# A change to a kernel

A Trainium2 kernel in raw Bass. Each change is traced through the code before it is run; then its result is given, and at the end why.

## The inputs

From the reference program:

~~~python
kernel_name = 'mk_early_fusion_embed_d1_tok_img768_r4_3b362c'
~~~

The reference program's inputs, by name, type and shape:

~~~text
x: float32 [8, 3, 128, 128]
x_txt: int32 [8, 128]
itok_BS_0_4999: int32 [8, 128]
mask_BS_i0_1: int32 [8, 128]
pos_BS: int32 [8, 128]
L0_tok_patch_w: float32 [192, 3, 16, 16]
L0_tok_patch_b: float32 [192]
L0_tok_ln_g: float32 [192]
L0_tok_ln_b: float32 [192]
L0_tok_qkv_w: float32 [192, 576]
L0_tok_qkv_b: float32 [576]
L0_tok_proj_w: float32 [192, 192]
L0_tok_proj_b: float32 [192]
L0_tok_ff1_w: float32 [192, 768]
L0_tok_ff1_b: float32 [768]
L0_tok_ff2_w: float32 [768, 192]
L0_tok_ff2_b: float32 [192]
L0_txt_word_table: float32 [30522, 192]
L0_txt_domain_table: float32 [1250, 128]
L0_txt_pos_table: float32 [128, 192]
L0_txt_type_table: float32 [2, 192]
L0_txt_proj_w: float32 [192, 128]
L0_txt_proj_b: float32 [192]
L0_txt_ln_gamma: float32 [192]
L0_txt_ln_beta: float32 [192]
L0_attn_ln1_g: float32 [192]
L0_attn_ln1_b: float32 [192]
L0_attn_attn_qkv_w: float32 [192, 576]
L0_attn_attn_qkv_b: float32 [576]
L0_attn_attn_proj_w: float32 [192, 192]
L0_attn_attn_proj_b: float32 [192]
L0_attn_ssm_qkv_w: float32 [192, 576]
L0_attn_ssm_qkv_b: float32 [576]
L0_attn_ssm_out_w: float32 [192, 192]
L0_attn_ssm_out_b: float32 [192]
L0_attn_ssm_ln_g: float32 [192]
L0_attn_ssm_ln_b: float32 [192]
L0_attn_out_w: float32 [192, 192]
L0_attn_out_b: float32 [192]
L0_attn_mlp_w1: float32 [192, 768]
L0_attn_mlp_b1: float32 [768]
L0_attn_mlp_w2: float32 [768, 192]
L0_attn_mlp_b2: float32 [192]
L0_attn_lnm_g: float32 [192]
L0_attn_lnm_b: float32 [192]
L0_ffn_gate_w: float32 [16, 192]
L0_ffn_shared_wg: float32 [2, 192, 768]
L0_ffn_shared_wu: float32 [2, 192, 768]
L0_ffn_shared_wd: float32 [2, 768, 192]
L0_ffn_wg: float32 [16, 192, 768]
L0_ffn_wu: float32 [16, 192, 768]
L0_ffn_wd: float32 [16, 768, 192]
~~~

## The kernel

This version passes the check below. Parts that the changes do not touch are left out, as marked.

~~~python
import numpy as np
import concourse.bass as bass
from concourse import mybir
from contextlib import ExitStack
F32 = mybir.dt.float32
I32 = mybir.dt.int32
U32 = mybir.dt.uint32
ALU = mybir.AluOpType
ACT = mybir.ActivationFunctionType
AX = mybir.AxisListType
B = 8
IMG = 64
TXT = 128
L = IMG + TXT
D = 192
DM = 128
DR = D - DM
REST = (slice(DR, DM), slice(0, DR))
FF = 768
FM = FF // 128
NH, DH = 12, 16
HG = NH // 4
NI = B * IMG
IT = NI // 128
PAIRS = B // 2
PT = 2 * L
TP = PT // 128
NT = PAIRS * TP
# ... lines 29 to 37 left out
HS = 32
UNITS = 6
GROUPS = PAIRS * HG
# ... lines 41 to 46 stand in the diff
DOWN_BANKS = (7, 5, 6)
CHUNKS = ((0, 0), (1, 0), (0, 1), (1, 1), (0, 2), (1, 2))
EARLY = 4
COLS = {}
_c = 0
for _name, _n in [("tok_ln_g", 2), ("tok_ln_b", 2), ("tok_ff1_b", FM), ("tok_ff2_b", 2), ("tok_q_b", HG),
                  ("tok_k_b", HG), ("tok_v_b", 2), ("tok_proj_b", 2), ("ln1_g", 2), ("ln1_b", 2), ("q_b", 3), ("k_b", 3),
                  ("attn_proj_b", 2), ("ssm_ln_g", 2), ("ssm_ln_b", 2),
                  ("lnm_g", 2), ("lnm_b", 2), ("mlp_b1", FM), ("iota", 1), ("kind", 1)]:
    COLS[_name] = _c
    _c += _n
NCOL = _c
# ... lines 59 to 64 left out
def build(nc, a, out):
    ctx = ExitStack()
    with ctx:
# ... lines 68 to 73 left out
        cols = sb("cols", [128, NCOL])
# ... lines 75 to 104 left out
        X = sb("X", [128, 2, NTOK])
        chosen = sb("chosen", [128, TOPK, NT, E_R])
        weight = sb("weight", [128, TOPK, NT])
        earlier = sb("earlier", [128, 128])
# ... lines 109 to 119 left out
        PS = ctx.enter_context(nc.psum_tensor("PS", [128, 8, 512], F32))
# ... lines 121 to 123 left out
        ld_txt = sem("ld_txt")
# ... lines 125 to 143 left out
        S = {n: sem(n) for n in names}
        scr = ExitStack()
        def tb(name, shape, dt=F32):
            return scr.enter_context(nc.sbuf_tensor(name, shape, dt))
        w_tff1 = tb("w_tff1", [128, 3, 3, 128])
        w_tff2 = tb("w_tff2", [128, FM, D])
        w_tproj = tb("w_tproj", [128, 3, 128])
# ... lines 151 to 153 left out
        y1T = tb("y1T", [128, 2, NI])
        words = tb("words", [128, B, D])
        aTA = tb("aTA", [128, 2, NI])
        ptA = tb("ptA", [128, HP, 128])
        w_patch = tb("w_patch", [128, FM, D])
# ... lines 159 to 170 stand in the diff
        pe_tab = tb("pe_tab", [128, 2, IMG])
        gam_txt = tb("gam_txt", [128, D])
        bet_txt = tb("bet_txt", [128, D])
        tq = tb("tq", [128, HG, NI])
        tk = tb("tk", [128, HG, NI])
        pA = tb("pA", [128, 2, NH, IMG])
        zA = tb("zA", [128, IT, D])
        oA = tb("oA", [128, IT, D])
        tv = tb("tv", [128, B, HP, DH + 1])
        mxA = tb("mxA", [128, NH])
        rcA = tb("rcA", [128, NH])
        pb2 = tb("pb2", [128, 2])
        ids = tb("ids", [128, 2, B], I32)
# ... lines 184 to 220 left out
        before = tb3("before", [128, NT, E_R])
# ... lines 222 to 245 left out
        def col(name, i=0, n=128):
            return cols[0:n, COLS[name] + i:COLS[name] + i + 1]
        def row(name, n=D):
            return rows[0:1, ROWS[name]:ROWS[name] + n]
        def values_at(p, s, kind, lo=0, hi=128, n=DH, count=1):
# ... lines 251 to 259 left out
        def head_rows(g, r, linear):
            first = (32 * (r // 2) if not linear else 64 + 32 * (r // 2)) if g == 2 else 64 * g + 32 * (r // 2)
# ... lines 262 to 275 left out
        def in_order(tile):
            def outer(eng, first, last):
                for i in range(first):
                    tile(i, i // 2, i % 2)
                rounds = (RT - first - last) // 2
                with eng.Fori(0, rounds) as r:
                    for k in range(2):
                        i = first + k
                        tile(r * 2 + i, r + i // 2, i % 2)
                for i in range(first + 2 * rounds, RT):
# ... lines 286 to 289 left out
        def _(sp):
            for dst, name in ((w_patch, "w_patch"), (patches, "patches")):
                sp.dma_start(dst[:, :, :], a[name]).then_inc(ld_patch, 16)
# ... lines 293 to 300 stand in the diff
            for dst, name in ((pe_tab, "pe_tab"), (w_tff2, "w_tff2"), (w_tv, "w_tv"), (w_tproj, "w_tproj")):
                sp.dma_start(dst[:, :, :], a[name]).then_inc(ld_tok, 16)
            sp.dma_start(b_ff2[:, :], a["b_ff2"]).then_inc(ld_tok, 16)
            for dst, name in ((w_qk, "w_qk"), (w_m1, "w_m1")):
                sp.dma_start(dst[:, :, :, :], a[name]).then_inc(ld_attn, 16)
            for dst, name in ((w_v, "w_v"), (w_so, "w_so"), (w_out, "w_out"), (w_pt, "w_pt"),
                              (w_m2, "w_m2"), (w_gate, "w_gate"), (rank, "rank")):
                sp.dma_start(dst[:, :, :], a[name]).then_inc(ld_attn, 16)
            for dst, name in ((causal, "causal"), (keep, "keep"), (parity, "parity"), (b_v, "b_v"), (b_so, "b_so"), (b_m2, "b_m2")):
# ... lines 310 to 316 stand in the diff
            sp.wait_ge(set_up, 3)
            sp.dma_start(x_slots.rearrange("(i p) d -> p i d", p=128),
                         zeros[:, :].rearrange("p (o d) -> p o d", o=1).broadcast_to([128, RT, D])).then_inc(S["zeroed"], 16)
            def load_weights(i, at, j):
                e = sp.value_load(expert[0:1, at], min_val=0, max_val=E_R - 1)
                sp.dma_start(w_rgu[:, j, :, :], a["wgu"][bass.ds(e, 1)].rearrange("o p c n -> p (o c) n")).then_inc(S[f"r_w{j}"], 16)
            sp.wait_ge(S["d_slot"], 2)
            for i in range(2):
                load_weights(i, slice(i, i + 1), i)
            sp.wait_ge(S["scattered"], 16 * TOPK * NT)
            def load(i, n, j):
                static = isinstance(i, int)
                at = slice(i, i + 1) if static else bass.ds(i, 1)
                if not static or i >= 2:
                    sp.wait_ge(S["r_xT"], i - 1)
                sp.dma_start(xs[:, j:j + 1, :], x_tiles[at].rearrange("o p d -> p o d")).then_inc(S[f"r_x{j}"], 16)
                if not static or i >= 2:
                    sp.wait_ge(S["r_u"], i - 1)
                    load_weights(i, at, j)
            in_order(load)(sp, 2, 1)
            for i in range(NT):
                sp.wait_ge(S["o_done"], i + 1)
                p, t = divmod(i, TP)
                if t == 0:
                    for k in range(2):
                        sp.dma_start(out[2 * p + k, 0:IMG, :], acc[IMG * k:IMG * k + IMG, i, :]).then_inc(stored, 16)
                else:
                    sp.dma_start(out[2 * p + t - 1, IMG:L, :], acc[:, i, :]).then_inc(stored, 16)
            sp.wait_ge(stored, 16 * 2 * B)
        @block.gpsimd
        def _(pool):
# ... lines 348 to 353 left out
            pool.memset(tv[:, :, :, DH:DH + 1], 1.0).then_inc(set_up, 1)
            def fetch(dst, table, j):
                for b in range(B):
                    pool.indirect_dma_start(dst[:, b, :], None, a[table],
# ... lines 358 to 365 left out
            def text_gain(b):
                pool.wait_ge(S["t_z"], b + 1)
# ... lines 368 to 374 stand in the diff
                if b >= 1:
                    text_gain(b - 1)
            text_gain(B - 1)
            pool.wait_ge(S["t_pm"], 4)
            pool.memset(va[:, :, DH:DH + 1], 1.0)
            pool.memset(va[:, :, DH + 1:HS], 0.0).then_inc(set_up, 1)
            pool.memset(sm[:, :, :], NEG).then_inc(set_up, 1)
            pool.memset(pb[:, :, :, SQ:PT], 0.0)
            for y, eps in enumerate((0.0, 1e-4)):
                ins = pool.memset(eps_sum[:, 12 * y:12 * y + 12], eps)
            ins.then_inc(set_up, 1)
            def norm_power(n, k, tiles):
                pool.wait_ge(S[f"p_ve{k}"], n + 1)
                pool.tensor_tensor(rs_in[:, tiles], ve_in[:, tiles], minus_half[:, 0:1].broadcast_to([128, tiles.stop - tiles.start]),
# ... lines 389 to 400 left out
            def phi(p, k):
                at = 4 * p + k + 1
                chunk = 1 + k // 2
                half = slice(0, 128) if k < 2 else slice(DR, 128)
# ... lines 405 to 414 left out
                if k % 2:
                    pool.tensor_tensor(km[half, chunk, :], km[half, chunk, :], e, ALU.add).then_inc(S["phi"], 1)
                else:
                    pool.tensor_tensor(rt[half, :], rt[half, :], e, ALU.add).then_inc(S["phi_s"], 1)
                    pool.wait_ge(S["phi_s"], 2 * p + k // 2 + 1)
                    for odd in range(2):
                        ins = pool.tensor_tensor(qm[half, odd, chunk, :], rt[half, :],
                                                 parity[half, 2 + odd:3 + odd].broadcast_to([n, PT]), ALU.mult)
                    ins.then_inc(S["phi"], 1)
# ... lines 424 to 430 left out
            for q in range(PAIRS + 1):
# ... lines 432 to 444 left out
                if q == 0:
                    pool.wait_ge(S["p_z"], B + IT)
# ... lines 447 to 490 left out
        def _(act):
# ... lines 492 to 494 left out
            for k in range(2):
                act.wait_ge(S["t_dT"], k + 1)
                act.activation(domT[:, 4 * k:4 * k + 4, :], PS[:, 6 + k, :].rearrange("p (b t) -> p b t", b=4), ACT.Copy).then_inc(S["t_dc"], 1)
            def gelu_tanh(base):
                for m in range(FM):
                    bank = m % 4 if base == 0 else 2 + m % 4
                    act.wait_ge(S["a_ff1"], base + m + 1)
                    act.activation(h1T[:, m, :], PS[:, bank, :], ACT.Gelu_apprx_tanh, bias=col("tok_ff1_b", m)
                                   ).then_inc(S["a_h"], 1)
            gelu_tanh(0)
            act.wait_ge(S["a_ff2"], 2)
            act.activation(y1T[:, 1, :], PS[:, 5, :], ACT.Identity, bias=col("tok_ff2_b", 1)).then_inc(S["a_y"], 1)
            for g in range(HG):
# ... lines 508 to 516 stand in the diff
                               ACT.Copy).then_inc(S["a_at"], 1)
            for i in range(IT):
                act.wait_ge(S["a_sub"], i + 1)
# ... lines 520 to 523 left out
                act.activation(ptA[:, :, :].rearrange("p h q -> p (h q)"),
                               PS[:, 4:6, :].rearrange("p a b -> p (a b)")[:, 0:HP * 128], ACT.Copy).then_inc(S["a_ptc"], 1)
# ... lines 526 to 529 left out
            def text_out(n):
                act.wait_ge(S["p_zT"], n + 1)
                for c in range(2):
                    seqs = X[:, c, :].rearrange("p (b s) -> p b s", s=L)
# ... lines 534 to 551 stand in the diff
                               scale=parity[rows, 0:1]).then_inc(S["q_even"], 1)
            def keys_out(chunk, bank, rows):
                act.activation(km[rows, chunk, :], PS[rows, bank, 0:PT], ACT.Identity, bias=cols[rows, COLS["k_b"] + chunk:COLS["k_b"] + chunk + 1]
                               ).then_inc(S["k_out"], 1)
            def exponents(p, k, bank, rows):
                c = COLS["q_b" if k % 2 == 0 else "k_b"] + 1 + k // 2
# ... lines 558 to 561 left out
                act.activation(ee[rows, k % 2, :], PS[rows, bank, 0:PT], ACT.Exp, bias=cols[rows, c:c + 1]).then_inc(S["phi_e"], 1)
            def project_out(p, k, banks):
                a, b = banks
# ... lines 565 to 576 left out
            def weights_out(u, hh):
# ... lines 578 to 580 left out
                act.activation(pts[:, hh, :], PS[:, 2, 0:PT], ACT.Copy).then_inc(S["pT_out"], 1)
# ... lines 582 to 588 left out
            def group_out(G, y):
# ... lines 590 to 592 left out
                act.activation(o_raw[:, y, :], PS[:, 3 + y, 0:PT], ACT.Copy).then_inc(S[("o_soft", "o_lin")[y]], 1)
            def attention_out(p):
# ... lines 595 to 598 left out
                act.activation(aoX[:, 1, :], flat[:, 0:2 * PT], ACT.Copy).then_inc(S["aT_out"], 1)
                act.activation(aoX[:, 0, 0:PT], flat[:, 2 * PT:3 * PT], ACT.Copy).then_inc(S["aT_out"], 1)
                act.activation(mix[DR:128, :], flat[DR:128, 3 * PT:4 * PT], ACT.Copy).then_inc(S["aT_out"], 1)
            def linear_turned(p):
                act.wait_ge(S["z1_mm"], p + 1)
                act.activation(zX[:, 1, :], PS[:, 7, 0:PT], ACT.Copy).then_inc(S["z1_out"], 1)
                act.activation(mix[0:DR, :], PS[0:DR, 6, 0:PT], ACT.Copy).then_inc(S["z1_out"], 1)
# ... lines 606 to 610 left out
            def gelu(p):
                for m in range(FM):
# ... lines 613 to 615 left out
                    act.activation(hT[:, m, :], PS[:, UP_BANKS[m], 0:PT], ACT.Gelu, bias=col("mlp_b1", m)).then_inc(S["up_out"], 1)
            def inputs_turned(p):
                act.wait_ge(S["c_x3T"], p + 1)
                act.activation(X[:, :, PT * p:PT * p + PT], PS[:, 6:8, 0:PT], ACT.Copy).then_inc(S["c_x3s"], 1)
            def step(q, j):
# ... lines 621 to 624 left out
                if j == 1 and q == 0:
                    act.wait_ge(S["fold_mm"], 2)
                    act.activation(w_po[:, 0, :], PS[:, 5, 0:D], ACT.Copy).then_inc(S["fold_a"], 1)
                    act.activation(w_po[DR:128, 2, :], PS[DR:128, 6, 0:D], ACT.Copy).then_inc(S["fold_a"], 1)
# ... lines 629 to 656 left out
                elif j == 5:
                    inputs_turned(p)
            act.wait_ge(set_up, 6)
# ... lines 660 to 665 stand in the diff
            def silu(first, last):
                for n in range(first, last + 1):
                    act.wait_ge(S["e_up"], n + 1)
# ... lines 669 to 671 left out
            def silu_loop(first, rounds):
                with act.Fori(0, rounds) as r:
                    for k in range(2):
                        act.wait_ge(S["e_up"], r * 2 + (first + k + 1))
                        act.wait_ge(S["e_gu"], r * 2 + (first + k - 1))
                        act.activation(sg[:, (first + k) % 2, :], PS[:, (first + k) % 2, :], ACT.Silu).then_inc(S["e_sg"], 1)
            def table_of(function, place):
                act.activation(carrier_a[:, place:place + 1], minus_half[:, 0:1], function)
# ... lines 680 to 708 left out
            def results_out(i, n, j):
# ... lines 710 to 712 left out
                act.activation(ys[:, j, :], PS[:, 4 + j, 0:D], ACT.Copy).then_inc(S["r_ye"], 1)
# ... lines 714 to 729 left out
        def _(dve):
# ... lines 731 to 733 left out
            def link(ins, alone=False):
                links[0] += 1
                ins.then_inc(vs, 1)
                dve.wait_ge(vs, links[1] + links[0])
                if alone:
                    carry()
# ... lines 740 to 744 left out
            dve.tensor_scalar(phi_b[:, :], cols[:, COLS["q_b"]:COLS["q_b"] + 6], 1e-4, None, ALU.add)
# ... lines 746 to 748 left out
            for i in range(IT):
                dve.wait_ge(S["a_rs"], i + 1)
                dve.tensor_scalar(zA[:, i, :], PS[:, i, 0:D], mv[:, i, 0:1], rs[:, i:i + 1], ALU.subtract, ALU.mult
                                  ).then_inc(S["a_z"], 1)
            dve.wait_ge(ld_tok, 7 * 16)
# ... lines 754 to 769 stand in the diff
                    dve.wait_ge(gathered[2 + b // 4], 64)
                dve.tensor_tensor(words[:, b, :], PS[:, 6 + b // 2 % 2, D * (b % 2):D * (b % 2) + D], words[:, b, :], ALU.add
                                  ).then_inc(S["t_rd"], 1)
                dve.wait_ge(S["t_rd"], b + 1)
                statistics(words[:, b, :], b, 1e-12, stT[:, :], mvT, veT).then_inc(S["t_ve"], 1)
            def text_norm(b):
# ... lines 776 to 797 stand in the diff
                link(dve.reduce_max(mxA[:, :].rearrange("p (r g) -> p r g", r=4), sc, AX.X))
                if i >= 2:
                    dve.wait_ge(S["a_pT"], i - 1)
                dve.tensor_tensor(pA[:, i % 2, :, :].rearrange("p (r g) k -> p r g k", r=4), sc,
                                  mxA[:, :].rearrange("p (r g o) -> p r g o", r=4, o=1).broadcast_to([128, 4, HG, IMG]),
# ... lines 803 to 805 left out
            def z_in(t):
                return zA[:, t, :] if t < IT else words[:, t - IT, :]
            def norm_statistics(src, tiles, done):
                for t in tiles:
                    ins = dve.bn_stats(st_in[:, t, :], src(t))
                link(ins, True)
                for t in tiles:
                    ins = dve.bn_aggr(mv_in[:, t, :], st_in[:, t, :])
                link(ins)
                at = slice(tiles[0], tiles[-1] + 1)
                dve.tensor_scalar(ve_in[:, at], mv_in[:, at, 1], 1e-5, None, ALU.add).then_inc(S[done], 1)
            def norm_apply(src, dst, tiles, n, ready, done):
                dve.wait_ge(S[ready], n + 1)
                for t in tiles:
                    dve.tensor_scalar(dst(t), src(t), mv_in[:, t, 0:1], rs_in[:, t:t + 1], ALU.subtract, ALU.mult
                                      ).then_inc(S[done], 1)
            def in_h(t):
                return h_sb[:, t, :]
            def in_acc(t):
# ... lines 825 to 846 stand in the diff
                    dve.wait_ge(S["a_on"], i)
                rc = rcA[:, :].rearrange("p (a k o) -> p a k o", a=2, o=1)
                link(dve.reciprocal(rc, o[:, :, :, DH:DH + 1]))
                dve.tensor_tensor(oA[:, i, :].rearrange("p (a k e) -> p a k e", a=2, e=DH), o[:, :, :, 0:DH],
                                  rc.broadcast_to([128, 2, HP, DH]), ALU.mult).then_inc(S["a_on"], 1)
            dve.wait_ge(S["a_pb"], 3)
            for c in range(2):
# ... lines 854 to 859 stand in the diff
                    k = (i * VB + kind_of) * NH
                    dve.memset(va[at:at + 1, k:k + NH, DH:DH + 1], n)
                k = (i * VB + V2T) * NH
                dve.memset(va[0:CH, k:k + NH, 0:DH + 1], 0.0)
            dve.wait_ge(ld_attn, 15 * 16)
            link(dve.tensor_scalar(q_be[:, :], cols[:, COLS["q_b"]:COLS["q_b"] + 3], parity[:, 0:1], None, ALU.mult))
            dve.tensor_tensor(const_b[:, :], cols[:, COLS["attn_proj_b"]:COLS["attn_proj_b"] + 2],
                              cols[:, COLS["ssm_ln_b"]:COLS["ssm_ln_b"] + 2], ALU.add).then_inc(S["set_b"], 1)
            dve.wait_ge(S["set_b"], 1)
            dve.tensor_copy(const_all[:, :, :], const_b[:, :].rearrange("p (c o) -> p c o", o=1).broadcast_to([128, 2, 128]))
            dve.tensor_scalar(w_po[:, 1, :], w_out[:, 1, :], col("ssm_ln_g", 1), None, ALU.mult)
            dve.tensor_scalar(w_po[0:DR, 2, :], w_out[0:DR, 2, :], col("ssm_ln_g", 0, DR), None, ALU.mult).then_inc(S["set_b"], 1)
# ... lines 872 to 893 left out
            def phi_linear(p, k, bank, rows):
                c = 1 + k // 2 + 3 * (k % 2)
                dst = km[rows, 1 + k // 2, :] if k % 2 else rt[rows, :]
                if k % 2 == 0 and 4 * p + k >= 2:
                    dve.wait_ge(S["phi"], 4 * p + k - 1)
                dve.tensor_scalar(dst, PS[rows, bank, 0:PT], phi_b[rows, c:c + 1], 1e-4, ALU.add, ALU.max).then_inc(S["phi_r"], 1)
# ... lines 900 to 923 left out
            def statistics_of(src, done):
                for t in range(TP):
                    ins = dve.bn_stats(st[:, t, :], src(t))
                link(ins, True)
                for t in range(TP):
                    ins = dve.bn_aggr(mv[:, t, :], st[:, t, :])
                link(ins)
                dve.tensor_scalar(ve[:, 0:TP], mv[:, 0:TP, 1], 1e-5, None, ALU.add).then_inc(S[done], 1)
            def normalised(src, dst, p, ready, done):
                dve.wait_ge(S[ready], p + 1)
                for t in range(TP):
                    dve.tensor_scalar(dst(t), src(t), mv[:, t, 0:1], rs[:, t:t + 1], ALU.subtract, ALU.mult).then_inc(S[done], 1)
# ... lines 936 to 939 left out
            def in_acc(p):
# ... lines 941 to 1089 left out
            for k in range(TOPK):
                top, first, hot = r1[:, 2 + k, :], r1[:, 0, :], chosen[:, k, :, :]
# ... lines 1092 to 1111 left out
            for t in range(NT):
                dst = before[:, t + 1, :] if t + 1 < NT else count[:, :]
# ... lines 1114 to 1146 left out
            def add_routed(s, done=None):
                dve.wait_ge(S[f"fetched{s}"], 16 * TOPK * 4)
                for k in range(TOPK):
                    for t in range(4 * s, 4 * s + 4):
                        ins = dve.scalar_tensor_tensor(acc[:, t, :], yg[k][:, t, :], weight[:, k, t:t + 1], acc[:, t, :],
                                                       ALU.mult, ALU.add)
                        if k == TOPK - 1 and done is not None:
                            ins.then_inc(S[done], 1)
# ... lines 1155 to 1168 left out
        def _(pe):
            def accumulate(dst, pairs):
                for k, (lhs, rhs) in enumerate(pairs):
                    mm = pe.matmul(dst, lhs, rhs, start=(k == 0), stop=(k == len(pairs) - 1))
                return mm
            def turn_split(low, high, src):
                pe.transpose(low, src[:, 0:DM], ident[:, :])
                return pe.transpose(high, src[:, DR:D], ident[:, :])
# ... lines 1177 to 1181 left out
            for i in range(IT):
                accumulate(PS[:, i, 0:D], [(patches[:, j, 128 * i:128 * i + 128], w_patch[:, j, :]) for j in range(FM)]
# ... lines 1184 to 1189 left out
            for i in range(IT):
                pe.wait_ge(S["a_z"], i + 1)
                at = slice(128 * i, 128 * i + 128)
                turn_split(PS[:, 4, at], PS[:, 5, at], zA[:, i, :]).then_inc(S["a_zT"], 1)
# ... lines 1194 to 1201 stand in the diff
                    mm = accumulate(PS[:, 6 + k % 2, D * (b % 2):D * (b % 2) + D],
                                    [(domT[:, b, :], w_txt[:, :]), (place_hot[:, b, :], w_pos[:, :]), (kind_hot[:, b, :], w_kind[:, :])])
                mm.then_inc(S["t_pm"], 1)
            def in_pairs(w, k, x, a, b, done):
                pe.matmul(PS[:, a, :], w[:, k, 0, :], x[:, 0, :], start=True, stop=False, skip_group_check=True)
                pe.matmul(PS[:, b, :], w[:, k, 1, :], x[:, 1, :], start=True, stop=False, skip_group_check=True)
                pe.matmul(PS[:, a, :], w[DR:128, k, 2, :], x[DR:128, 1, :], start=False, stop=True, skip_group_check=True
                          ).then_inc(S[done], 1)
                pe.matmul(PS[:, b, :], w[0:DR, k, 2, :], x[0:DR, 0, :], start=False, stop=True, skip_group_check=True
                          ).then_inc(S[done], 1)
            def tok_up(src, base, bank0):
                for k in range(3):
# ... lines 1214 to 1224 stand in the diff
                    mm = pe.matmul(PS[:, 4 + c, :], w_tff2[:, m, DR * c:DR * c + 128], h1T[:, m, :], start=(m == 0), stop=(m == FM - 1),
# ... lines 1226 to 1233 stand in the diff
                    pe.wait_ge(S["a_q"], 1)
# ... lines 1235 to 1254 stand in the diff
                for w in range(2):
                    at = 128 * i + IMG * w
                    for r in range(4):
                        for g in range(HG):
                            mm = pe.matmul(PS[IMG * w:IMG * w + IMG, r, IMG * g:IMG * g + IMG],
                                           tq[32 * r:32 * r + DH, g, at:at + IMG], tk[32 * r:32 * r + DH, g, at:at + IMG],
                                           start=True, stop=True)
                mm.then_inc(S["a_s"], 1)
            def img_turn_outputs(i):
                pe.wait_ge(S["a_on"], i + 1)
                turn_split(PS[:, 7, 256:384], PS[:, 7, 384:512], oA[:, i, :]).then_inc(S["a_oT"], 1)
# ... lines 1266 to 1271 stand in the diff
                if i + 1 < IT:
                    img_scores(i + 1)
                pe.wait_ge(S["a_exp"], i + 1)
                if i >= 1:
                    pe.wait_ge(S["a_ptc"], i)
                for k in range(HP):
                    mm = pe.transpose(PS[:, 4 + k // 4, 128 * (k % 4):128 * (k % 4) + 128],
                                      pA[:, i % 2, 2 * k:2 * k + 2, :].rearrange("p h k -> p (h k)"), ident[:, :])
                mm.then_inc(S["a_pT"], 1)
# ... lines 1281 to 1286 stand in the diff
                        for half in range(2):
                            keys = slice(64 * half, 64 * half + 64)
                            mm = pe.matmul(PS[IMG * w:IMG * w + IMG, 6 + half, (DH + 1) * k:(DH + 1) * (k + 1)],
                                           ptA[keys, k, IMG * w:IMG * w + IMG], tv[keys, 2 * i + w, k, :], start=True, stop=True)
# ... lines 1291 to 1293 left out
            for c in range(2):
                pe.matmul(PS[:, 2 + c, :], w_tproj[:, c, :], aTA[:, c, :], start=True, stop=False, skip_group_check=True)
            for c, rows_c in enumerate(REST):
                pe.matmul(PS[:, 2 + c, :], w_tproj[rows_c, 2, :], aTA[rows_c, 1 - c, :], start=False, stop=True, skip_group_check=True
                          ).then_inc(S["a_pj"], 1)
            def turn_text(n):
                pe.wait_ge(S["p_z"], 4 * n + 4)
                if n >= 1:
                    pe.wait_ge(S["p_xn"], n)
                for b in range(4 * n, 4 * n + 4):
# ... lines 1304 to 1313 stand in the diff
                at = slice(128 * i, 128 * i + 128)
                for m in range(FM):
                    if i == 0:
                        pe.wait_ge(S["a_h"], FM + m + 1)
                    pe.matmul(PS[:, 6 + i % 2, 0:D], h1T[:, m, at], w_tff2[:, m, :], start=(m == 0), stop=False, skip_group_check=True)
# ... lines 1319 to 1330 stand in the diff
                pe.matmul(PS[:, a, 0:PT], w_qk[:, k, 0, :], X[:, 0, at], start=True, stop=False, skip_group_check=True)
                pe.matmul(PS[:, b, 0:PT], w_qk[:, k, 1, :], X[:, 1, at], start=True, stop=False, skip_group_check=True)
                pe.matmul(PS[:, a, 0:PT], w_qk[DR:128, k, 2, :], X[DR:128, 1, at], start=False, stop=True, skip_group_check=True
                          ).then_inc(S["pj_mm"], 1)
                pe.matmul(PS[:, b, 0:PT], w_qk[0:DR, k, 2, :], X[0:DR, 0, at], start=False, stop=True, skip_group_check=True
                          ).then_inc(S["pj_mm"], 1)
            def project_values(p, s, banks):
                a, b = banks
                first = PT * p + L * s
                head, tail = slice(first, first + 128), slice(first + CH, first + L)
                pe.matmul(PS[:, a, 0:2 * D], X[:, 0, head], w_v[:, 0, :], start=True, stop=False, skip_group_check=True)
                pe.matmul(PS[:, b, 0:2 * D], X[:, 1, tail], w_v[:, 1, :], start=True, stop=False, skip_group_check=True)
                pe.matmul(PS[:, a, 0:2 * D], X[DR:128, 1, head], w_v[DR:128, 2, :], start=False, stop=True, skip_group_check=True
                          ).then_inc(S["v_mm"], 1)
                pe.matmul(PS[:, b, 0:2 * D], X[0:DR, 0, tail], w_v[0:DR, 2, :], start=False, stop=True, skip_group_check=True
# ... lines 1346 to 1356 left out
            def scores(q, j):
                g, odd = divmod(j, 2)
                first = PT * q
# ... lines 1360 to 1373 left out
            def linear_scores(q, j):
                g, s = divmod(j, 2)
                first = L * s
# ... lines 1377 to 1454 left out
            def state_out(p):
# ... lines 1456 to 1458 left out
                for t in range(TP):
                    rows = (slice(DR, 128), slice(0, DR))[t % 2]
                    mm = pe.matmul(PS[:, 5 + t, 0:D], half_of(x, 1 - t % 2, t)[rows, :], w_so[rows, 2, :], start=False, stop=True,
                                   skip_group_check=True)
# ... lines 1463 to 1495 left out
            def fold():
                pe.wait_ge(S["set_b"], 2)
                for n, (bank, lo, k) in enumerate(((5, 0, slice(0, 128)), (6, DR, slice(128, D)))):
                    pe.matmul(PS[lo:128, bank, 0:D], w_pt[:, 0, k], w_out[:, 0, :], start=True, stop=False, skip_group_check=True)
                    pe.matmul(PS[lo:128, bank, 0:D], w_pt[DR:128, 1, k], w_out[DR:128, 2, :], start=False, stop=True,
                              skip_group_check=True).then_inc(S["fold_mm"], 1)
# ... lines 1502 to 1594 left out
            def step(q, j):
# ... lines 1596 to 1619 left out
                third_filler(q, j)
                G = 3 * q + j // 2 - 1
                if j % 2 == 0 and 0 <= G < GROUPS:
# ... lines 1623 to 1632 stand in the diff
            pe.wait_ge(S["phi_r"], 2)
            for q in range(PAIRS):
                for j in range(UNITS):
                    step(q, j)
            def up_units(first, last):
                for n in range(first, last + 1):
# ... lines 1639 to 1708 left out
            def turn_tokens(n, j):
                pe.wait_ge(S[f"r_x{j}"], n * 16 + 16)
                turn_split(PS[:, 6 + j, 0:128], PS[:, 6 + j, 128:256], xs[:, j, :]).then_inc(S["r_xT"], 1)
# ... lines 1712 to 1718 left out
            def up(i, n, j):
# ... lines 1720 to 1722 left out
                def dst(k, m):
                    return PS[:, 2 * k + m // 4, 128 * (m % 4):128 * (m % 4) + 128]
                for k, read in enumerate(("r_sg", "r_h")):
                    if not static or i >= 1:
                        pe.wait_ge(S[read], i)
                    for m in range(FM):
                        pe.matmul(dst(k, m), w_rgu[:, j, k, 128 * m:128 * m + 128], xt[:, j, k, :], start=(m % 4 == 0), stop=False,
                                  skip_group_check=True)
# ... lines 1731 to 1747 left out
def layout(i):
# ... lines 1749 to 1765 left out
    def both(v):
        return np.stack([v[0:DM], v[DR:]], 1)
# ... lines 1768 to 1775 left out
    tqkv, tb = i["L0_tok_qkv_w"], i["L0_tok_qkv_b"]
# ... lines 1777 to 1779 left out
    a["w_tv"] = np.ascontiguousarray(both(turned(tqkv[:, 2 * D:])))
    proj = np.ascontiguousarray(turned(i["L0_tok_proj_w"].T).T)
    a["w_tproj"] = np.ascontiguousarray(pairs(np.stack([proj[:, 0:DM], proj[:, DR:]], 1))[:, 0])
# ... lines 1783 to 1789 stand in the diff
    w1, b1 = i["L0_attn_attn_qkv_w"], i["L0_attn_attn_qkv_b"]
    w2, b2 = i["L0_attn_ssm_qkv_w"], i["L0_attn_ssm_qkv_b"]
    parts = [w[:, k * D:k * D + D] for w in (w1, w2) for k in (0, 1)]
    q, k, q2, k2 = parts
    a["w_qk"] = pairs(np.stack([q[:, 0:DM], k[:, 0:DM], q2[:, 0:DM], k2[:, 0:DM], np.concatenate([q[:, DM:], q2[:, DM:]], 1),
                                np.concatenate([k[:, DM:], k2[:, DM:]], 1)], 1))
    a["w_v"] = halves(np.concatenate([w1[:, 2 * D:], w2[:, 2 * D:]], 1))
    a["w_so"], a["w_out"] = halves(i["L0_attn_ssm_out_w"]), halves(i["L0_attn_out_w"])
    a["w_pt"] = np.ascontiguousarray(halves(np.ascontiguousarray(i["L0_attn_attn_proj_w"].T))[:, 0:3:2])
    a["w_m1"] = pairs(i["L0_attn_mlp_w1"].reshape(D, FM, 128))
    a["w_m2"] = chunks(i["L0_attn_mlp_w2"], 128)
    a["b_v"] = shared_rows(np.concatenate([b1[2 * D:], b2[2 * D:]]))
    a["b_so"], a["b_m2"] = shared_rows(i["L0_attn_ssm_out_b"]), shared_rows(i["L0_attn_mlp_b2"])
    gate = i["L0_ffn_gate_w"].T
    a["w_gate"] = np.ascontiguousarray(np.stack([gate[0:DM], gate[DR:]], 1))
    v = {"tok_ff1_b": (i["L0_tok_ff1_b"], 128), "tok_q_b": (spread(tb[0:D]).reshape(-1), 128),
         "tok_k_b": (spread(tb[D:2 * D]).reshape(-1), 128), "mlp_b1": (i["L0_attn_mlp_b1"], 128)}
    v = {n: vec(*x) for n, x in v.items()}
# ... lines 1808 to 1814 stand in the diff
        x, y = b1[k * D:k * D + D], b2[k * D:k * D + D]
        v[n] = np.stack([x[0:DM], y[0:DM], np.concatenate([x[DM:], y[DM:]])], 1)
    a["cols"] = np.ascontiguousarray(np.concatenate([v[n] for n in COLS], 1))
    r = {"patch_b": i["L0_tok_patch_b"], "out_b": i["L0_attn_out_b"]}
    a["rows"] = np.concatenate([r[n] for n in ROWS])[None]
    a["word_table"], a["domain_table"] = i["L0_txt_word_table"], i["L0_txt_domain_table"]
    a["ids"] = np.ascontiguousarray(np.stack([i["itok_BS_0_4999"].T, i["x_txt"].T], 1))
    for n, g, u in (("wgu", "wg", "wu"), ("shared_gu", "shared_wg", "shared_wu")):
        g, u = i["L0_ffn_" + g], i["L0_ffn_" + u]
        a[n] = np.ascontiguousarray(np.stack([g[:, 0:DM], u[:, DR:], np.concatenate([u[:, 0:DR], g[:, DM:]], 1)], 2))
    for n in ("wd", "shared_wd"):
        a[n] = np.ascontiguousarray(i["L0_ffn_" + n].reshape(-1, FM, 128, D).transpose(0, 2, 1, 3))
    a["ident"] = np.eye(128, dtype=f)
    a["earlier"] = np.triu(np.ones((128, 128), f), 1)
    a["steps"] = np.ascontiguousarray(np.broadcast_to(np.arange(NT, dtype=f) * f(128), (128, NT)))
    even = (np.arange(128) // DH % 2 == 0).astype(f)
    a["parity"] = np.ascontiguousarray(np.stack([even * f(DH ** -0.5), (1 - even) * f(DH ** -0.5), even, 1 - even], 1))
# ... lines 1832 to 1855 left out
~~~

## The check

Each version is built for the chip and then run in the instruction-level simulator with its race detector on. The run must end, and the outputs must be finite and agree with the reference within bounds. A version can fail by a data race, a semaphore race, a deadlock, NaN or inf, wrong values, a read of memory that it has not written, or a refusal by the build. The simulator fills memory that was never written with NaN and refuses most reads of bytes that still belong to an earlier tile.

## Change 1, to the kernel above

~~~diff
--- before.py
+++ after.py
@@ -41,6 +41,7 @@
 HP = NH // 2
 TURNED_HEADS = [4 * (k % HG) + k // HG for k in list(range(0, NH, 2)) + list(range(1, NH, 2))]
 WARM = 18
+VB0 = 4 * HP * DH
 VA, V2A, VT, V2T, VI = range(5)
 VB = 5
 UP_BANKS = (5, 6, 7, 5, 6, 7)
@@ -159,12 +160,13 @@
         patches = tb("patches", [128, FM, NI])
         place = tb("place", [128, B * TXT], I32)
         place_hot = tb("place_hot", [128, B, TXT])
-        kind = tb("kind", [3, B * TXT], I32)
-        kind_hot = tb("kind_hot", [3, B, TXT])
+        kind = tb("kind", [2, B * TXT], I32)
+        kind_hot = tb("kind_hot", [2, B, TXT])
         dom = tb("dom", [128, B, 128])
         w_txt = tb("w_txt", [128, D])
         w_pos = tb("w_pos", [128, D])
-        w_kind = tb("w_kind", [3, D])
+        w_kind = tb("w_kind", [2, D])
+        b_kind = tb("b_kind", [2, D])
         domT = tb("domT", [128, B, 128])
         w_tqk = tb("w_tqk", [128, HG, 3, 128])
         w_tv = tb("w_tv", [128, 2, D])
@@ -293,8 +295,8 @@
             for dst, name in ((ident, "ident"), (cols, "cols"), (rows, "rows")):
                 sp.dma_start(dst[:, :], a[name]).then_inc(ld_const, 16)
             sp.dma_start(place[:, :], a["place"].broadcast_to([128, B * TXT])).then_inc(ld_txt, 16)
-            sp.dma_start(kind[:, :], a["kind"].broadcast_to([3, B * TXT])).then_inc(ld_txt, 16)
-            for dst, name in ((w_txt, "w_txt"), (w_pos, "w_pos"), (w_kind, "w_kind"), (gam_txt, "gam_txt"), (bet_txt, "bet_txt")):
+            sp.dma_start(kind[:, :], a["kind"].broadcast_to([2, B * TXT])).then_inc(ld_txt, 16)
+            for dst, name in ((w_txt, "w_txt"), (w_pos, "w_pos"), (w_kind, "w_kind"), (b_kind, "b_kind"), (gam_txt, "gam_txt"), (bet_txt, "bet_txt")):
                 sp.dma_start(dst[:, :], a[name]).then_inc(ld_txt, 16)
             sp.dma_start(w_tff1[:, :, :, :], a["w_tff1"]).then_inc(ld_tok, 16)
             sp.dma_start(w_tqk[:, :, :, :], a["w_tqk"]).then_inc(ld_tok, 16)
@@ -310,7 +312,7 @@
                 sp.dma_start(dst[:, :], a[name]).then_inc(ld_attn, 16)
             for dst, name in ((earlier, "earlier"), (steps, "steps"), (tile_no, "tile_no")):
                 sp.dma_start(dst[:, :], a[name]).then_inc(ld_moe, 16)
-            sp.wait_ge(S["p_zT"], 2 + IT)
+            sp.wait_ge(S["p_zT"], 4)
             for e in range(E_S):
                 sp.dma_start(w_sgu[:, e, :, :], a["shared_gu"][e]).then_inc(ld_moe, 16)
                 sp.dma_start(w_sdn[:, e, :, :], a["shared_wd"][e]).then_inc(ld_moe, 16)
@@ -368,7 +370,7 @@
                 pool.tensor_tensor(words[:, b, :], words[:, b, :], gam_txt[:, :], ALU.mult).then_inc(S["t_g"], 1)
                 pool.wait_ge(S["t_g"], b + 1)
                 pool.tensor_tensor(h_sb[:, IT + b, :], words[:, b, :], bet_txt[:, :], ALU.add).then_inc(S["h_txt"], 1)
-            pool.wait_ge(ld_txt, 7 * 16)
+            pool.wait_ge(ld_txt, 8 * 16)
             for b in range(B):
                 pool.wait_ge(S["t_ve"], b + 1)
                 pool.tensor_tensor(rsT[:, b:b + 1], veT[:, b:b + 1], minus_half[:, 0:1], ALU.pow).then_inc(S["t_rs"], 1)
@@ -508,9 +510,10 @@
                 act.wait_ge(S["a_mm"], 2 * g + 2)
                 act.activation(tk[:, g, :], PS[:, (2 * g) % 4 + 1, :], ACT.Identity, bias=col("tok_k_b", g)).then_inc(S["a_k"], 1)
             act.activation(carrier_a[:, 14:15], minus_half[:, 0:1], ACT.Exp)
-            act.wait_ge(S["a_vmm"], 1)
-            act.activation(tv[:, 0:4, :, 0:DH], PS[:, 6, 0:4 * 96].rearrange("p (w k e) -> p w k e", w=4, e=DH), ACT.Copy
-                           ).then_inc(S["a_v"], 1)
+            for k in range(2):
+                act.wait_ge(S["a_vmm"], k + 1)
+                act.activation(tv[:, 4 * k:4 * k + 4, :, 0:DH], PS[:, 4 + k, 0:VB0].rearrange("p (w k e) -> p w k e", w=4, e=DH), ACT.Copy
+                               ).then_inc(S["a_v"], 1)
             def outputs_out(i):
                 act.wait_ge(S["a_oT"], i + 1)
                 act.activation(aTA[:, :, 128 * i:128 * i + 128], PS[:, 7, 256:512].rearrange("p (c t) -> p c t", c=2),
@@ -534,18 +537,17 @@
                     ins = act.activation(seqs[:, 4 * n:4 * n + 4, IMG:L], PS[:, c, :].rearrange("p (b s) -> p b s", b=4),
                                          ACT.Identity, bias=col("ln1_b", c), scale=col("ln1_g", c))
                 ins.then_inc(S["p_xn"], 1)
-            def images_out(i):
-                act.wait_ge(S["p_zT"], 2 + i + 1)
+            def images_out(i, n, banks):
+                act.wait_ge(S["p_zT"], 2 + min(i, 1) + 1)
                 for c in range(2):
                     seqs = X[:, c, :].rearrange("p (b s) -> p b s", s=L)
-                    ins = act.activation(seqs[:, 2 * i:2 * i + 2, 0:IMG], PS[:, 2 * (i % 2) + c, 0:128].rearrange("p (b s) -> p b s", b=2),
+                    ins = act.activation(seqs[:, 2 * i:2 * i + 2 * n, 0:IMG], PS[:, banks[c], 0:128 * n].rearrange("p (b s) -> p b s", s=IMG),
                                          ACT.Identity, bias=col("ln1_b", c), scale=col("ln1_g", c))
                 ins.then_inc(S["p_xn"], 1)
+            gelu_tanh(FM)
             text_out(0)
-            gelu_tanh(FM)
             text_out(1)
-            for i in range(IT):
-                images_out(i)
+            images_out(0, 1, (0, 1))
             def even_queries(p, chunk, bank, rows):
                 act.wait_ge(S["q_odd"], 2 * p + chunk // 2 + 1)
                 act.activation(qm[rows, 0, chunk, :], PS[rows, bank, 0:PT], ACT.Identity, bias=q_be[rows, chunk:chunk + 1],
@@ -660,6 +662,7 @@
             act.wait_ge(S["set_b"], 1)
             project_out(0, 0, (5, 6))
             project_out(0, 1, (3, 4))
+            images_out(1, 3, (2, 7))
             for q in range(PAIRS):
                 for j in range(UNITS):
                     step(q, j)
@@ -754,16 +757,15 @@
             for c in range(2):
                 ins = dve.tensor_scalar(pe_tab[:, c, :], pe_tab[:, c, :], col("tok_ln_b", c), None, ALU.add)
             link(ins)
+            dve.wait_ge(ld_txt, 8 * 16)
+            dve.tensor_scalar(place_hot[:, :, :].rearrange("p b t -> p (b t)"), place[:, :], col("iota"), None, ALU.is_equal)
+            dve.tensor_scalar(kind_hot[:, :, :].rearrange("p b t -> p (b t)"), kind[:, :], col("kind", 0, 2), None, ALU.is_equal)
+            dve.tensor_tensor(w_kind[:, :], w_kind[:, :], b_kind[:, :], ALU.add).then_inc(S["t_hot"], 1)
             dve.wait_ge(S["a_zT"], IT)
             for c in range(2):
                 dve.scalar_tensor_tensor(xT[:, c, :].rearrange("p (b s) -> p b s", s=IMG),
                                          PS[:, 4 + c, :].rearrange("p (b s) -> p b s", s=IMG), col("tok_ln_g", c),
                                          pe_tab[:, c:c + 1, :].broadcast_to([128, B, IMG]), ALU.mult, ALU.add).then_inc(S["a_x"], 1)
-            dve.wait_ge(ld_txt, 7 * 16)
-            dve.tensor_scalar(place_hot[:, :, :].rearrange("p b t -> p (b t)"), place[:, :], col("iota"), None, ALU.is_equal
-                              ).then_inc(S["t_hot"], 1)
-            link(dve.tensor_scalar(kind_hot[:, :, :].rearrange("p b t -> p (b t)"), kind[:, :], col("kind", 0, 3), None, ALU.is_equal))
-            dve.memset(kind_hot[0:1, :, :], 1.0).then_inc(S["t_hot"], 1)
             def text_sum(b):
                 if b % 2 == 0:
                     dve.wait_ge(S["t_pm"], b // 2 + 1)
@@ -776,22 +778,23 @@
                 dve.wait_ge(S["t_rs"], b + 1)
                 dve.tensor_scalar(words[:, b, :], words[:, b, :], mvT[:, b, 0:1], rsT[:, b:b + 1], ALU.subtract, ALU.mult
                                   ).then_inc(S["t_z"], 1)
-            for b in range(4):
-                text_sum(b)
+            def text_sums(*seqs):
+                for b in seqs:
+                    text_sum(b)
+            def text_norms(*seqs):
+                for b in seqs:
+                    text_norm(b)
+            text_sums(0, 1)
             dve.wait_ge(S["a_ff2"], 1)
             dve.tensor_scalar(y1T[:, 0, :], PS[:, 4, :], col("tok_ff2_b", 0), None, ALU.add).then_inc(S["a_y"], 1)
-            for b in range(4):
-                text_norm(b)
+            text_sums(2, 3)
+            text_norms(0, 1)
             for g in range(HG):
                 dve.wait_ge(S["a_mm"], 2 * g + 1)
                 dve.tensor_scalar(tq[:, g, :], PS[:, (2 * g) % 4, :], col("tok_q_b", g), DH ** -0.5, ALU.add, ALU.mult
                                   ).then_inc(S["a_q"], 1)
-            for b in range(4, B):
-                text_sum(b)
-            dve.wait_ge(S["a_vmm"], 2)
-            dve.tensor_copy(tv[:, 4:8, :, 0:DH], PS[:, 7, 0:4 * 96].rearrange("p (w k e) -> p w k e", w=4, e=DH)).then_inc(S["a_v"], 1)
-            for b in range(4, B):
-                text_norm(b)
+            text_sums(4, 5)
+            text_norms(2, 3)
             def less_maximum(i):
                 dve.wait_ge(S["a_s"], i + 1)
                 sc = PS[:, 0:4, 0:HG * IMG].rearrange("p r (g k) -> p r g k", k=IMG)
@@ -825,22 +828,23 @@
                 return acc[:, tile_of(t), :]
             text_tiles = range(IT, IT + B)
             less_maximum(0)
+            text_sums(6, 7)
             dve.wait_ge(S["a_pb"], 2)
-            dve.tensor_tensor(pb2[:, :], PS[:, 4:6, HP * 128 - 512], cols[:, COLS["tok_proj_b"]:COLS["tok_proj_b"] + 2], ALU.add
+            dve.tensor_tensor(pb2[:, :], PS[:, 4:6, VB0], cols[:, COLS["tok_proj_b"]:COLS["tok_proj_b"] + 2], ALU.add
                               ).then_inc(S["a_pb"], 1)
             for i in range(IT):
                 if i + 1 < IT:
                     dve.wait_ge(S["a_sub"], i + 1)
                     less_maximum(i + 1)
                 if i == 0:
+                    text_norms(4, 5, 6, 7)
+                elif i == 1:
                     dve.wait_ge(S["h_txt"], B)
                     norm_statistics(in_h, text_tiles, "p_ve1")
-                elif i == 1:
+                elif i == 2:
                     norm_apply(in_h, in_acc, text_tiles, 0, "p_rs1", "p_x")
                     dve.wait_ge(S["p_x"], B)
                     norm_statistics(in_acc, text_tiles, "p_ve2")
-                elif i == 2:
-                    norm_apply(in_acc, z_in, text_tiles, 0, "p_rs2", "p_z")
                 dve.wait_ge(S["a_o"], i + 1)
                 o = PS[:, 6:8, 0:HP * (DH + 1)].rearrange("p a (k e) -> p a k e", e=DH + 1)
                 if i >= 1:
@@ -854,6 +858,7 @@
                 dve.wait_ge(S["a_pj"], c + 1)
                 dve.scalar_tensor_tensor(y1T[:, c, :], PS[:, 2 + c, :], pb2[:, c:c + 1], xT[:, c, :],
                                          ALU.add, ALU.add).then_inc(S["a_x1"], 1)
+            norm_apply(in_acc, z_in, text_tiles, 0, "p_rs2", "p_z")
             dve.wait_ge(set_up, 6)
             for i in range(4):
                 for kind_of, at, n in ((VA, 0, 1.0 + CH), (VT, 0, 1.0 + CH), (VI, CH, 2.0 * CH)):
@@ -1194,8 +1199,8 @@
             def text_terms(k):
                 if k < 2:
                     pe.wait_ge(S["t_dc"], k + 1)
-                    pe.wait_ge(S["t_hot"], 2)
-                    pe.wait_ge(ld_txt, 7 * 16)
+                    pe.wait_ge(S["t_hot"], 1)
+                    pe.wait_ge(ld_txt, 8 * 16)
                 else:
                     pe.wait_ge(S["t_rd"], 2 * k - 2)
                 for b in (2 * k, 2 * k + 1):
@@ -1214,11 +1219,10 @@
                     if k == 2:
                         pe.wait_ge(S["a_h"], base + 2)
                     in_pairs(w_tff1, k, src, bank0 + 2 * k % 4, bank0 + 2 * k % 4 + 1, "a_ff1")
+            text_terms(0)
             pe.wait_ge(ld_tok, 7 * 16)
             pe.wait_ge(S["a_x"], 2)
             tok_up(xT, 0, 0)
-            text_terms(0)
-            text_terms(1)
             for m in range(FM):
                 pe.wait_ge(S["a_h"], m + 1)
                 for c in range(2):
@@ -1226,8 +1230,7 @@
                                    skip_group_check=True)
                     if m == FM - 1:
                         mm.then_inc(S["a_ff2"], 1)
-            text_terms(2)
-            text_terms(3)
+            text_terms(1)
             pe.wait_ge(S["a_y"], 2)
             for g in range(HG):
                 if g == 2:
@@ -1235,20 +1238,25 @@
                     pe.wait_ge(S["a_k"], 1)
                 in_pairs(w_tqk, g, y1T, (2 * g) % 4, (2 * g) % 4 + 1, "a_mm")
             for c in range(2):
-                pe.matmul(PS[:, 4 + c, HP * 128 - 512:HP * 128 - 511], w_tproj[:, c, :], col("tok_v_b", c), start=True, stop=False,
+                pe.matmul(PS[:, 4 + c, VB0:VB0 + 1], w_tproj[:, c, :], col("tok_v_b", c), start=True, stop=False,
                           skip_group_check=True)
             for c, rows_c in enumerate(REST):
-                pe.matmul(PS[:, 4 + c, HP * 128 - 512:HP * 128 - 511], w_tproj[rows_c, 2, :],
+                pe.matmul(PS[:, 4 + c, VB0:VB0 + 1], w_tproj[rows_c, 2, :],
                           cols[rows_c, COLS["tok_v_b"] + 1 - c:COLS["tok_v_b"] + 2 - c],
                           start=False, stop=True, skip_group_check=True).then_inc(S["a_pb"], 1)
-            pe.wait_ge(S["t_rd"], B)
             for k in range(2):
                 for w in range(4 * k, 4 * k + 4):
                     for half in range(2):
-                        mm = accumulate(PS[64 * half:64 * half + 64, 6 + k, 96 * (w % 4):96 * (w % 4) + 96],
-                                        [(y1T[:, 0, IMG * w:IMG * w + IMG], w_tv[:, 0, 96 * half:96 * half + 96]),
-                                         (y1T[DR:128, 1, IMG * w:IMG * w + IMG], w_tv[DR:128, 1, 96 * half:96 * half + 96])])
+                        pe.matmul(PS[64 * half:64 * half + 64, 4 + k, 96 * (w % 4):96 * (w % 4) + 96], y1T[:, 0, IMG * w:IMG * w + IMG],
+                                  w_tv[:, 0, 96 * half:96 * half + 96], start=(w % 4 == 0), stop=False, skip_group_check=True)
+            for k in range(2):
+                for w in range(4 * k, 4 * k + 4):
+                    for half in range(2):
+                        mm = pe.matmul(PS[64 * half:64 * half + 64, 4 + k, 96 * (w % 4):96 * (w % 4) + 96],
+                                       y1T[DR:128, 1, IMG * w:IMG * w + IMG], w_tv[DR:128, 1, 96 * half:96 * half + 96],
+                                       start=False, stop=True, skip_group_check=True)
                 mm.then_inc(S["a_vmm"], 1)
+            text_terms(2)
             def img_scores(i):
                 if i >= 1:
                     pe.wait_ge(S["a_sub"], i)
@@ -1266,6 +1274,7 @@
             pe.wait_ge(S["a_q"], HG)
             pe.wait_ge(S["a_k"], HG)
             img_scores(0)
+            text_terms(3)
             pe.wait_ge(S["a_v"], 2)
             pe.wait_ge(S["a_pb"], 3)
             for i in range(IT):
@@ -1281,6 +1290,8 @@
                 if i >= 1:
                     img_turn_outputs(i - 1)
                     pe.wait_ge(S["a_at"], i)
+                else:
+                    pe.wait_ge(S["t_rd"], B)
                 pe.wait_ge(S["a_ptc"], i + 1)
                 for k in range(HP):
                     for w in range(2):
@@ -1304,10 +1315,9 @@
                     at = slice(128 * (b % 4), 128 * (b % 4) + 128)
                     mm = turn_split(PS[:, 0, at], PS[:, 1, at], words[:, b, :])
                 mm.then_inc(S["p_zT"], 1)
-            turn_text(0)
             pe.wait_ge(S["a_x1"], 2)
             tok_up(y1T, FM, 2)
-            turn_text(1)
+            turn_text(0)
             for i in range(IT):
                 if i >= 2:
                     pe.wait_ge(S["h_img"], i - 1)
@@ -1319,12 +1329,16 @@
                 pe.matmul(PS[:, 6 + i % 2, 0:128], y1T[:, 0, at], ident[:, :], start=False, stop=False, skip_group_check=True)
                 pe.matmul(PS[:, 6 + i % 2, 128:D], y1T[DR:128, 1, at], ident[DR:128, DR:128], start=False, stop=True, skip_group_check=True
                           ).then_inc(S["a_hmm"], 1)
+                if i == 1:
+                    turn_text(1)
+            def turn_images(first, last, banks):
+                for i in range(first, last + 1):
+                    pe.wait_ge(S["p_z"], B + i + 1)
+                    at = slice(128 * (i - first), 128 * (i - first) + 128)
+                    mm = turn_split(PS[:, banks[0], at], PS[:, banks[1], at], zA[:, i, :])
+                mm.then_inc(S["p_zT"], 1)
             pe.wait_ge(S["p_xn"], 2)
-            for i in range(IT):
-                if i >= 2:
-                    pe.wait_ge(S["p_xn"], 2 + i - 1)
-                pe.wait_ge(S["p_z"], B + i + 1)
-                turn_split(PS[:, 2 * (i % 2), 0:128], PS[:, 2 * (i % 2) + 1, 0:128], zA[:, i, :]).then_inc(S["p_zT"], 1)
+            turn_images(0, 0, (0, 1))
             def project(p, k, banks):
                 at = slice(PT * p, PT * p + PT)
                 a, b = banks
@@ -1623,10 +1637,12 @@
                     turn_heads(G)
             pe.wait_ge(set_up, 6)
             pe.wait_ge(ld_attn, 15 * 16)
-            pe.wait_ge(S["p_xn"], 2 + IT)
+            pe.wait_ge(S["p_xn"], 3)
             project(0, 0, (5, 6))
             project(0, 1, (3, 4))
+            turn_images(1, 3, (2, 7))
             project_values(0, 0, (0, 1))
+            pe.wait_ge(S["p_xn"], 4)
             project_values(0, 1, (2, 7))
             pe.wait_ge(S["v_out"], 4)
             pe.wait_ge(S["phi_e"], 2)
@@ -1783,7 +1799,8 @@
     a["b_ff2"] = shared_rows(i["L0_tok_ff2_b"])
     a["place"], a["kind"] = (np.ascontiguousarray(i[n].reshape(1, -1)) for n in ("pos_BS", "mask_BS_i0_1"))
     a["w_pos"] = i["L0_txt_pos_table"]
-    a["w_kind"] = np.ascontiguousarray(np.concatenate([i["L0_txt_proj_b"][None], i["L0_txt_type_table"]], 0))
+    a["w_kind"] = i["L0_txt_type_table"]
+    a["b_kind"] = np.ascontiguousarray(np.broadcast_to(i["L0_txt_proj_b"], (2, D)))
     a["w_txt"] = np.ascontiguousarray(i["L0_txt_proj_w"].T)
     a["gam_txt"] = np.ascontiguousarray(np.broadcast_to(i["L0_txt_ln_gamma"], (128, D)))
     a["bet_txt"] = np.ascontiguousarray(np.broadcast_to(i["L0_txt_ln_beta"], (128, D)))
@@ -1808,7 +1825,7 @@
     for n in ("ln_g", "ln_b", "ff2_b", "proj_b"):
         v["tok_" + n] = both(i["L0_tok_" + n])
     v["tok_v_b"] = both(turned(tb[2 * D:]))
-    v["iota"], v["kind"] = np.arange(128, dtype=f)[:, None], np.arange(-1, 127, dtype=f)[:, None]
+    v["iota"], v["kind"] = np.arange(128, dtype=f)[:, None], np.arange(128, dtype=f)[:, None]
     for n in ("ln1_g", "ln1_b", "attn_proj_b", "ssm_ln_g", "ssm_ln_b", "lnm_g", "lnm_b"):
         v[n] = both(i["L0_attn_" + n])
     for n, k in (("q_b", 0), ("k_b", 1)):
~~~

### Trace

1. Hunks in order.
 - `VB0 = 4 * HP * DH` = 4·6·16 = 384.
 - `kind`, `kind_hot` and `w_kind` go from 3 to 2 partitions; `b_kind` [2, 192] is new.
 - SP: `ld_txt` gains one DMA, and its wait on `p_zT` goes from 6 to 4.
 - Pool: waits on `ld_txt` at 8·16.
 - ACT: `tv` comes from banks 4 and 5, both halves; `gelu_tanh(FM)` goes before `text_out(0)`; `images_out(i, n, banks)` is called as (0, 1, (0,1)) and later (1, 3, (2,7)).
 - DVE: the hot codes move before `a_x`; text sums and norms are regrouped; `pb2` reads column 384; the text `norm_apply` to `z_in` moves after `a_x1`.
 - PE: text terms move; `tok_v_b` column and values go to banks 4 and 5 in two passes; `t_rd` wait moves; `turn_text` and image transposes move.
 - Layout: `w_kind`, `b_kind` and the `kind` column.

2. Counts on `ld_txt`: place, kind, then w_txt, w_pos, w_kind, b_kind, gam_txt, bet_txt make 8. Pool, DVE and PE all wait for 128. Only the full total is used, so a mix of partial completions cannot satisfy a wait. The check closes.

3. Does the kind term keep its value? Formerly row 0 of ones carried the bias and rows 1 and 2 matched kinds 0 and 1. Now the `kind` column holds 0, 1 on two partitions, and `w_kind` gets `b_kind` added. The input is named `mask_BS_i0_1`, so exactly one row is hot and the bias enters once. `t_hot` rises on the last of three DVE instructions, and DVE is strict FIFO and drains its pipe between ops by the Trainium skill. The `w_kind` add reads neither hot tensor, so no in-engine dependency needs `link`. PE waits `t_hot` 1, the only increment left.

4. First text terms. `text_terms(0)` precedes `tok_up(xT, 0, 0)`. It needs `t_dc` 1; ACT makes both `t_dc` copies before `gelu_tanh(0)`. The DVE part needs only loads before `a_zT`. No cycle. Bank 6 is freed by `t_dc` 1, bank 7 by `t_dc` 2 before `text_terms(1)`.
 For k=2, `t_rd` ≥ 2 frees bank 6; for k=3, `t_rd` ≥ 4 frees bank 7. DVE `text_sums(0, 1)` needs `t_pm` 1, `(2, 3)` needs 2, after FF2; `a_y` lies between, so `text_terms(1)` does not wait on anything later.

5. Do Pool and DVE deadlock over the text norms? Pool trip b waits `t_ve` b+1, then `text_gain(b-1)` waits `t_z` b. DVE sums 0 to 3 precede norms 0 and 1; norm 1 needs `t_rs` 2, after Pool's `text_gain(0)` is not required (it follows the pow of b=1). Norm 3 needs `t_rs` 4: Pool passes `text_gain(2)` only after it, `text_gain(1)` needs `t_z` 2, already given. Norms 4 to 7 come after sums 4 to 7. `h_txt` B is waited at i=1, after them. It ends.

6. Values. Pass one has `start=(w % 4 == 0)` per half. For k=0, w=0, half 0, this clears bank 4's bits on quadrants 0 and 1; half 1 clears 2 and 3. For w=1 to 3 the bits are clear, so the matmul overwrites. Pass two adds with K=64 at rows 64 to 127. All 384 columns are summed correctly. Does the clearing harm column 384, written just before by the bias matmul? Only bits are cleared, the data stay, as the Trainium skill says of `first_mm`; the group there is already complete. The values are right.

7. Bank conflict on 4 and 5: `pb2` is read by DVE with `PS[:, 4:6, VB0]` on `a_pb` 2, which PE raises before the value matmuls. Could DVE read during them? `less_maximum(0)` comes first and waits `a_s` 1, raised by `img_scores(0)`, after the values in PE order; matmuls complete in order. Then `text_sums(6, 7)` waits `t_pm` 4. So the writes are finished. PE writes 4 and 5 again only after `a_v` 2 and `a_pb` 3.
 One pair has no semaphore: ACT's `tv` copies and this DVE read, both reads. The chip also objects to reads of the same bank and quadrant in the same cycle. ACT becomes ready at `a_vmm`; the DVE read lies behind six text matmuls, 24 score matmuls, a reduction, a subtraction, three more stages of PE text work and two statistics. ACT has two 384-column copies, perhaps after a table load. They do not meet in any plausible timing, and no bytes are changed by either.

8. Attention loop. At i=0 PE waits `t_rd` 8 before writing banks 6 and 7; DVE's sums 6 and 7 precede `less_maximum(1)`, so they are reached without the outputs. `img_scores(1)` waits `a_sub` 1, independent of it. At i=1 text statistics, at i=2 apply and second statistics, then the final apply after `a_x1` on `p_rs2` 1. `turn_text(0)` waits `p_z` 4 and follows `tok_up(y1T, FM, 2)`, which needs only `a_x1` and ACT's gelu, now first on ACT. No cycle.

9. Banks in the tail. `tok_up` uses 2 to 5; 2 and 3 were read under `a_x1` 2, and 4 and 5 under `a_ptc`. `turn_text(0)` uses 0 and 1, free since the scores were subtracted. `turn_text(1)` at i=1 waits `p_xn` 1, and ACT reaches `text_out(0)` after all gelus, which PE has already fed. `turn_images(0, 0, (0, 1))` waits `p_xn` 2.

10. `p_zT` now totals 2 + 1 + 1 = 4. `images_out(0)` waits 3, `images_out(1)` waits 4, SP waits 4: all `zA` reads by PE are then done, the same point as the old 6. `images_out(1, 3, (2, 7))` reads 384 columns as 6 sequences of 64 into `seqs[:, 2:8, 0:IMG]`. Tile 0 covers sequences 0 and 1, which are all that pair 0's projections read. `project` waits `p_xn` 3. `project_values(0, 1)` and later pairs follow `p_xn` 4.
 ACT order: `project_out(0, 0)`, `project_out(0, 1)`, `images_out(1)`. PE order: both projections, `turn_images(1, 3)`, values. The orders match, so no deadlock.

11. Are banks 6 and 7 free of the `a_hmm` results? Tiles 2 and 3 use them, and PE explicitly waits only `h_img` 2. `project(0, 0)` writes bank 6 after `p_xn` 3, which rests on `p_z` B+1. If DVE normalises image tiles as one group, as `norm_statistics` over `tiles` suggests, all four `h_img` reads precede that `p_z`. The DVE lines are left out, so this is not settled. Bank 2 was read by the gelus, already waited.

12. Does `project_out(0, *)`, now before `zA` tiles 1 to 3 are transposed, write bytes that share space with `zA`? The declarations of `qm`, `km` and `rt` are left out. Other projection tensors such as `va` are filled by Pool while `zA` is live, which fits storage outside `zA`. The shift of 768 bytes from `b_kind` likewise cannot be measured against the overlays.

13. Weighing. No printed line gives a certain fault. The riskiest new access is `project(0, 0)` into bank 6 on `p_xn` 3, closed only through `p_z`; second is the `tv` and `pb2` read pair, which only reads. The forecast is a pass, with a data race as the leading alternative.

Verdict before the run: it passes the check (chance of passing: 70 in 100).

### Result

The version failed with a data race.

~~~text
PsumBankConflict: PSUM bank conflict (core 0): DVE READ(PS) and the earlier Activation READ(PS) both use PSUM bank 4, partitions 0-31, and nothing orders them: the earlier instruction is Activation instruction #15 and engine DVE is only synchronized with Activation instructions through #13.
Prior Instruction I-795 : ACT Activation wait:S[a_vmm]>=1 out=[dt.float32@tv_set:[[816, 128], [17, 24], [1, 16]]] in=[dt.float32@PS_set+2048:[[4096, 128], [1, 384]], 0, 1, 0] func=ActivationFunctionType.Copy  update:S[a_v]++1
Current Instruction I-1909 : DVE TensorTensor wait:S[a_pb]>=2 out=[dt.float32@pb2_set:[[2, 128], [1, 2]]] in=[dt.float32@PS_set+2432:[[4096, 128], [512, 2]], dt.float32@cols_set+20:[[50, 128], [1, 2]]] op=AluOpType.add  update:S[a_pb]++1
~~~

## Trying a fix

Step 7 found this pair and dismissed it on timing: I-795 is the first `tv` copy, which reads bank 4, and I-1909 is the `pb2` read on `a_pb` 2. The second copy reads bank 5. The DVE read must also wait for both copies, `a_v` 2.

~~~diff
--- before.py
+++ after.py
@@ -831,4 +831,5 @@
             text_sums(6, 7)
             dve.wait_ge(S["a_pb"], 2)
+            dve.wait_ge(S["a_v"], 2)
             dve.tensor_tensor(pb2[:, :], PS[:, 4:6, VB0], cols[:, COLS["tok_proj_b"]:COLS["tok_proj_b"] + 2], ALU.add
                               ).then_inc(S["a_pb"], 1)
~~~

Both increments of `a_v` now come from ACT, one per copy, so count 2 orders the `pb2` read after the reads of banks 4 and 5. The copies need only `a_vmm`, which PE raises before `img_scores(0)`, and never wait for `pb2`, so no cycle arises. No count or space changes. The remaining risk is a hidden fault in left-out lines: bank 6 before `project(0, 0)`, or scratch space shared with `zA` or `b_kind`. Chance of passing: 80 in 100.

The patched version passed the check.

The run confirms that the pair was the only fault the check found; on a chip the patched version was not run. The wait for `a_v` 2 cures it: each copy raises `a_v` by one, so both precede the `pb2` read. The forecast's worry about left-out lines was a guess, and no fault of that kind showed.

## Why change 1 failed

The deciding rule is in the message and in the Trainium skill's PSUM page: two engines on one bank and quadrant at once collide, two reads of different columns included, with error 1004 and mostly wrong data for the readers. Before the change the banks were apart: `tv` came from banks 6 and 7, while `pb2` read column 256 of banks 4 and 5. A chip is harmed if the reads coincide; whether they would here is not run.

The trace in hindsight. Step 7 found the pair, then closed on "They do not meet in any plausible timing, and no bytes are changed by either." Distance in time is no order, and bytes left unchanged do not save the readers. The printed waits already showed the gap: PE raises `a_pb` 2 before `a_vmm`, no printed DVE wait before the read names `a_v`, and PE itself waits for `a_v` 2 only after the work that raises `a_s` 1 and `t_pm` 4. Those two waits therefore show the DVE that the value matmuls are finished, but not that ACT's copies are.

Step 7's list of intervening work is also inflated: the "three more stages of PE text work" are the one call `text_terms(3)`.

Step 13 then said that "No printed line gives a certain fault" and ranked this pair second, behind bank 6. The bank 6 question of step 11 was never a finding; the patched version keeps that code, and the check accepted it.

To carry over. When a change moves results into a PSUM bank that another engine also reads, look for a wait, or a chain of waits, that orders each pair of accesses by different engines to the same bank and quadrant, two reads of different columns included; a long stretch of work between them does not count.
